# A change to a kernel

A Trainium2 kernel in Tile. Each change is traced through the code before it is run; then its result is given, and at the end why.

## The kernel

This version passes the check below. Parts that the changes do not touch are left out, as marked.

~~~python
from contextlib import ExitStack, nullcontext
import concourse.bass as bass
import concourse.tile as tile
from concourse import mybir
from concourse.masks import make_identity
from concourse._compat import with_exitstack
F32 = mybir.dt.float32
F32R = mybir.dt.float32r
I32 = mybir.dt.int32
U32 = mybir.dt.uint32
AF = mybir.ActivationFunctionType
ALU = mybir.AluOpType
AX = mybir.AxisListType
PSUM = bass.MemoryType.PSUM
DRAM = bass.MemoryType.DRAM
D = 256
H = 16
HD = 16
S = 1024
E = 8
HID = 352
# ... lines 22 to 31 stand in the diff
    nc = tc.nc
    NB = x.shape[0]
    NT = NB * S
    T = NT // 128
    NG = 2 * NT // GRP + E - 1
    def f32(a):
        return a.bitcast(F32) if a.dtype == F32R else a
    def dma(out, in_):
        return nc.sync.dma_start(out=f32(out), in_=f32(in_))
    const = ctx.enter_context(tc.tile_pool(name="const", bufs=1))
    sb = ctx.enter_context(tc.tile_pool(name="sb", bufs=2))
    ps = ctx.enter_context(tc.tile_pool(name="ps", bufs=2, space=PSUM))
# ... lines 44 to 50 stand in the diff
    xtd = [dr.tile([128, 2, 2, S], F32R, name=f"xtd{b}") for b in range(NB)]
    xsd = dr.tile([NG * GRP, D], F32, name="xsd")
    yd = dr.tile([NG * GRP, D], F32, name="yd")
    ident = const.tile([128, 128], F32, name="ident")
    make_identity(nc, ident)
    bqk = const.tile([128, 2, 2], F32, name="bqk")
    dma(out=bqk[:, 0, :], in_=bq.rearrange("(c p) -> p c", p=128))
    dma(out=bqk[:, 1, :], in_=bk.rearrange("(c p) -> p c", p=128))
    bvb = const.tile([128, D], F32, name="bvb")
    dma(out=bvb, in_=bv.partition_broadcast(128))
    bob = sb.tile([128, D], F32, tag="tanh", bufs=2, name="bob")
    dma(out=bob, in_=bo.partition_broadcast(128))
    def split(hi, lo, src):
# ... lines 64 to 74 stand in the diff
        dma(out=wqkv[i], in_=wt)
    wo = const.tile([128, 2, 4, D], F32R, name="wo")
    wos = sb.tile([128, 4, D], F32, tag="nat", bufs=2, name="wos")
    nc.vector.memset(wos, 0.0)
    for j in range(4):
        dma(out=wos[32 * j:32 * j + HD],
                          in_=Wo.rearrange("(g j d) n -> j d g n", j=4, d=HD)[j])
    split(wo[:, 0], wo[:, 1], wos)
    qst = [const.tile([128, S], F32R, name=f"qst{i}") for i in range(NSLOT)]
    kst = [const.tile([128, S], F32R, name=f"kst{i}") for i in range(NSLOT)]
    slope = const.tile([1, 2 * H], F32, name="slope")
    sl = const.tile([1, H], F32, name="sl")
    for h in range(H):
        nc.vector.memset(sl[:, h:h + 1], 1.0 / 2.0 ** (h / H))
    sl2 = slope.rearrange("o (h t) -> o h t", t=2)
    shi = const.tile([1, H], F32R, name="shi")
    nc.scalar.copy(shi, sl)
    nc.vector.tensor_copy(sl2[:, :, 0], shi.bitcast(F32))
    nc.vector.tensor_tensor(sl2[:, :, 1], sl, shi.bitcast(F32), ALU.subtract)
    qext = dr.tile([2 * H, S], F32R, name="qext")
    qes = sb.tile([2 * H, S], F32R, tag="nat", bufs=2, name="qes")
    onerow = sb.tile([1, 512], F32, tag="t", bufs=3, name="onerow")
    nc.vector.memset(onerow, 1.0)
    for hf in range(2):
        p = gen_bank([2 * H, 512], "slp")
        nc.tensor.matmul(p, slope, onerow, start=True, stop=True)
        nc.scalar.copy(qes[:, hf * 512:(hf + 1) * 512], p)
    dma(out=qext[:, :], in_=qes)
    posi = sb.tile([1, S], I32, tag="nat", bufs=2, name="posi")
    nc.gpsimd.iota(posi, pattern=[[1, S]], base=1 - S, channel_multiplier=0)
    pos = sb.tile([1, 2, S], F32R, tag="nat", bufs=2, name="pos")
    nc.vector.tensor_copy(pos[:, 0], posi)
    nc.vector.memset(pos[:, 1].bitcast(F32), 1.0)
    for i in range(NSLOT):
        for j in range(2):
            r = 64 * j + 48
            for e in range(4):
                dma(out=kst[i][r + e:r + e + 1], in_=pos[:, e // 2])
    vt = [const.tile([128, 8, H, HD + 1], F32, name=f"vt{i}") for i in range(2)]
    for v in vt:
        nc.gpsimd.memset(v[:, :, :, HD], 1.0)
    logits = const.tile([128, T, E], F32, name="logits")
    slots = const.tile([128, 2, T], U32, name="slots")
    prob = const.tile([128, 2, T], F32, name="prob")
    gexp = const.tile([1, NG], I32, name="gexp")
    def transpose_split(src, name):
        xt = sb.tile([128, 2, 2, GRP], F32R, tag="xT", bufs=3, name=name)
        p = gen_bank([128, 2, GRP], "tp")
        for c in range(2):
            for k in range(2):
                nc.tensor.transpose(p[:, c, k * 128:(k + 1) * 128],
                                    src[:, k, c * 128:(c + 1) * 128], ident)
# ... lines 127 to 165 stand in the diff
                    for (pa, pb) in PARTS:
                        nc.tensor.matmul(p, wg[:, pa, c], xtt[:, pb, c], start=n == 0, stop=n == 5)
# ... lines 168 to 228 stand in the diff
    def load_slot(t):
        if t >= 8 * NB:
            return
        b, s = divmod(t, 8)
        m, s = divmod(s, 4)
        for qk, dst in ((0, qst[t % NSLOT]), (1, kst[t % NSLOT])):
            nat = nats[b, m, qk]
            for j in range(2):
                h = 2 * s + j
                for r, part in enumerate((0, 1, 0) if qk == 0 else (0, 0, 1)):
                    r0 = 64 * j + HD * r
                    dma(out=dst[r0:r0 + HD], in_=nat[HD * h:HD * h + HD, part])
                if qk == 0:
                    hh = 8 * m + h
# ... lines 243 to 260 stand in the diff
        nc.scalar.copy(hl[:, 0], p)
        nc.vector.tensor_tensor(hl[:, 1], p, hl[:, 0].bitcast(F32), ALU.subtract)
        md = dr.tile([2, 32, 128], F32R, tag="md", bufs=2, name="md")
        dma(out=md.rearrange("r q t -> q r t"), in_=hl)
# ... lines 265 to 354 stand in the diff
        buf = [bt[:, i].rearrange("p (t e) -> p t e", e=E) for bt in big for i in range(3)]
        L = logits
        smt = sb.tile([128, 4, T], F32, tag="t", bufs=3, name="smt")
        sm = [smt[:, i] for i in range(4)]
        m1, m2, i1, r1 = sm
        ei = sb.tile([128, E], I32, tag="rei", bufs=1, name="ei")
        nc.gpsimd.iota(ei, pattern=[[1, E]], base=0, channel_multiplier=0)
        ef = sb.tile([128, E], F32, tag="ref", bufs=1, name="ef")
        nc.vector.tensor_copy(ef, ei)
        em = sb.tile([128, E], F32, tag="rem", bufs=1, name="em")
        nc.vector.tensor_scalar(em, ef, -float(E), None, ALU.add)
        def eb(t):
            return t.unsqueeze(1).to_broadcast([128, T, E])
        def tb(t):
            return t.unsqueeze(2).to_broadcast([128, T, E])
        oh1, oh2, L2, w, cum, u = buf
        def argtop(src, m, oh):
            nc.vector.tensor_reduce(m, src, AX.X, ALU.max)
            nc.vector.tensor_tensor(w, src, tb(m), ALU.is_equal)
            nc.vector.tensor_tensor(w, w, eb(em), ALU.mult)
            nc.vector.tensor_reduce(i1, w, AX.X, ALU.min)
            nc.vector.tensor_tensor(oh, eb(em), tb(i1), ALU.is_equal)
        argtop(L, m1, oh1)
        nc.vector.scalar_tensor_tensor(L2, oh1, -3.0e38, L, ALU.mult, ALU.add)
        argtop(L2, m2, oh2)
        nc.vector.tensor_tensor(m2, m2, m1, ALU.subtract)
        nc.scalar.activation(m2, m2, AF.Exp)
        nc.vector.tensor_scalar(m1, m2, 1.0, None, ALU.add)
        nc.vector.reciprocal(prob[:, 0], m1)
        nc.vector.tensor_tensor(prob[:, 1], m2, prob[:, 0], ALU.mult)
        nc.vector.tensor_tensor(w, oh1, oh2, ALU.add)
        upper = sb.tile([128, 128], F32, tag="h1", bufs=3, name="upper")
        nc.gpsimd.memset(upper, 1.0)
        nc.gpsimd.affine_select(out=upper, in_=upper, pattern=[[1, 128]], compare_op=ALU.is_gt,
                                fill=0.0, base=0, channel_multiplier=-1)
        ones = sb.tile([128, 128], F32, tag="h1", bufs=3, name="ones")
# ... lines 391 to 397 left out
        step = 1
        while step < T:
# ... lines 400 to 402 left out
            step *= 2
        cnt = sb.tile([128, E], I32, tag="rc", bufs=1, name="cnt")
        nc.vector.tensor_scalar(cnt, a[:, T - 1], float(GRP - 1), None, ALU.add)
        nc.vector.tensor_scalar(cnt, cnt, ~(GRP - 1), None, ALU.bitwise_and)
        end = sb.tile([128, 2, E], F32, tag="rend", bufs=1, name="end")
        pad = sb.tile([128, E], F32, tag="rpad", bufs=1, name="pad")
        nc.vector.tensor_copy(pad, cnt)
        nc.vector.tensor_copy(end[:, 0], pad)
        ea, eo = end[:, 0], end[:, 1]
        for step in (1, 2, 4):
            nc.vector.tensor_copy(eo[:, 0:step], ea[:, 0:step])
            nc.vector.tensor_tensor(eo[:, step:], ea[:, step:], ea[:, :E - step], ALU.add)
            ea, eo = eo, ea
        nc.vector.tensor_tensor(eo, ea, pad, ALU.subtract)
        nc.vector.tensor_tensor(c, a, tot.rearrange("p (t e) -> p t e", e=E), ALU.subtract)
        nc.vector.tensor_tensor(c, c, pre.rearrange("p (t e) -> p t e", e=E), ALU.add)
        nc.vector.tensor_tensor(c, c, eb(eo), ALU.add)
        for i, oh in enumerate((oh1, oh2)):
            nc.vector.tensor_tensor(w, c, oh, ALU.mult)
            nc.vector.tensor_reduce(r1, w, AX.X, ALU.add)
            nc.vector.tensor_copy(slots[:, i], r1)
        gi = sb.tile([1, NG], I32, tag="rgi", bufs=1, name="gi")
        nc.gpsimd.iota(gi, pattern=[[GRP, NG]], base=0, channel_multiplier=0)
        gf = sb.tile([1, NG], F32, tag="rgf", bufs=1, name="gf")
        nc.vector.tensor_copy(gf, gi)
        ge = sb.tile([1, NG, E], F32, tag="oh", bufs=1, name="ge")
        nc.vector.tensor_tensor(ge, gf.unsqueeze(2).to_broadcast([1, NG, E]),
                                ea[0:1].unsqueeze(1).to_broadcast([1, NG, E]), ALU.is_ge)
        nc.vector.tensor_reduce(gf, ge, AX.X, ALU.add)
# ... lines 432 to 603 stand in the diff
        'L0_ffn_W3', 'L0_ffn_Ws1', 'L0_ffn_Ws2', 'L0_ffn_Ws3']
def kernel(**inputs):
    import numpy as _np
    import concourse.bacc as _bacc
    import concourse.tile as _tile
    from concourse import mybir as _mybir
    from concourse.bass_utils import run_bass_kernel_spmd as _run
    nc = _bacc.Bacc("TRN2", target_bir_lowering=False, num_devices=1)
    arrays, args = {}, []
    for name in _INS:
        a = _np.ascontiguousarray(inputs[name])
        arrays[f"in_{name}_dram"] = a
        args.append(nc.dram_tensor(f"in_{name}_dram", a.shape, _mybir.dt.from_np(a.dtype), kind="ExternalInput").ap())
    args.append(nc.dram_tensor("out_0_dram", inputs['L0_attn_x'].shape, F32, kind="ExternalOutput").ap())
# ... lines 618 to 621 left out
~~~

## The check

Each version is built for the chip and then run in the instruction-level simulator with its race detector on. The run must end, and the outputs must be finite and agree with the reference within bounds. A version can fail by a data race, a semaphore race, a deadlock, NaN or inf, wrong values, a read of memory that it has not written, or a refusal by the build. The simulator fills memory that was never written with NaN and refuses most reads of bytes that still belong to an earlier tile. Tile gives a tile its slot at its first write; tiles of one tag take their slots in the order in which the code first writes them, while other ready work may be reordered; a deadlock over slots is found when the kernel is built.

## Change 1, to the kernel above

~~~diff
--- before.py
+++ after.py
@@ -22,10 +22,12 @@
 GRP = 256
 EPS = 1e-5
 BLK = ((0, 128), (128, 128), (256, 96))
-W1O, W2O, W3O, WCOLS = 0, 2 * HID, 4 * HID, 4 * HID + 3 * D
+W1O, W2O, W3O = 0, 2 * HID, 4 * HID
 PARTS = ((0, 0), (1, 0), (0, 1))
 KROWS = 50
 NSLOT = 5
+XSB = 3
+EB = 6
 @with_exitstack
 def block_kernel(ctx: ExitStack, tc, x, Wq, bq, Wk, bk, Wv, bv, Wo, bo,
                  Wg, W1, W2, W3, Ws1, Ws2, Ws3, out):
@@ -44,7 +46,8 @@
     dr = ctx.enter_context(tc.tile_pool(name="dr", bufs=1, space=DRAM))
     def gen_bank(shape, name):
         return ps.tile(shape, F32, tag="gen", bufs=3, name=name)
-    wd = dr.tile([E + 2, 128, 2 * WCOLS], F32R, name="wd")
+    w12d = dr.tile([E + 2, 128, 2 * W3O], F32R, name="w12d")
+    w3d = dr.tile([E + 2, 128, 6 * D], F32R, name="w3d")
     wqkv = dr.tile([3, 128, 2, 2, D], F32R, name="wqkv")
     base = [dr.tile([128, 8, D], F32, name=f"base{b}") for b in range(NB)]
     xhd = [dr.tile([128, 8, D], F32, name=f"xhd{b}") for b in range(NB)]
@@ -64,11 +67,11 @@
         nc.scalar.copy(hi, src)
         nc.vector.tensor_tensor(lo, src, hi.bitcast(F32), ALU.subtract)
     wg = const.tile([128, 2, 2, E], F32R, name="wg")
-    st = sb.tile([128, 2, E], F32, tag="xs", bufs=3, name="wgs")
+    st = sb.tile([128, 2, E], F32, tag="xs", bufs=XSB, name="wgs")
     dma(out=st, in_=Wg.rearrange("(c p) e -> p c e", p=128))
     split(wg[:, 0], wg[:, 1], st)
     for i, w in enumerate((Wq, Wk, Wv)):
-        st = sb.tile([128, 2, D], F32, tag="xs", bufs=3, name="wst")
+        st = sb.tile([128, 2, D], F32, tag="xs", bufs=XSB, name="wst")
         dma(out=st, in_=w.rearrange("(c p) n -> p c n", p=128))
         wt = sb.tile([128, 2, 2, D], F32R, tag="xT", bufs=3, name="wt")
         split(wt[:, 0], wt[:, 1], st)
@@ -127,39 +130,51 @@
         nc.scalar.copy(xt[:, 0], p)
         nc.vector.tensor_tensor(xt[:, 1], p, xt[:, 0].bitcast(F32), ALU.subtract)
         return xt
-    def norm(b):
+    def ln_half(b, q):
         xb = x[b].rearrange("(t p) d -> p t d", p=128)
-        for q in range(2):
-            nt = sb.tile([128, 2, 4, D], F32, tag="wb", bufs=2, name="ln")
-            xt, xh = nt[:, 0], nt[:, 1]
-            dma(out=xt, in_=xb[:, 4 * q:4 * q + 4])
-            stats = sb.tile([128, 4, 6], F32, tag="lns", bufs=2, name="stats")
-            mv = sb.tile([128, 4, 2], F32, tag="lnm", bufs=2, name="mv")
-            for k in range(4):
-                nc.vector.bn_stats(stats[:, k], xt[:, k])
-                nc.vector.bn_aggr(mv[:, k], stats[:, k])
-            ve = sb.tile([128, 4], F32, tag="ln1", bufs=2, name="ve")
-            nc.vector.tensor_scalar(ve, mv[:, :, 1], EPS, None, ALU.add)
-            sd = sb.tile([128, 4], F32, tag="ln2", bufs=2, name="sd")
-            nc.scalar.activation(sd, ve, AF.Sqrt)
-            r = sb.tile([128, 4], F32, tag="ln3", bufs=2, name="r")
-            nc.vector.reciprocal(r, sd)
-            w = sb.tile([128, 4], F32, tag="ln4", bufs=2, name="w")
-            nc.vector.tensor_tensor(w, r, r, ALU.mult)
-            nc.vector.tensor_tensor(w, w, ve, ALU.mult)
-            nc.vector.tensor_scalar(w, w, -0.5, 1.5, ALU.mult, ALU.add)
-            nc.vector.tensor_tensor(r, r, w, ALU.mult)
-            for k in range(4):
-                nc.vector.tensor_scalar(xh[:, k], xt[:, k], mv[:, k, 0:1], r[:, k:k + 1],
-                                        ALU.subtract, ALU.mult)
-            nc.gpsimd.tensor_tensor(xt, xt, bob.unsqueeze(1).to_broadcast([128, 4, D]), ALU.add)
-            dma(out=base[b][:, 4 * q:4 * q + 4], in_=xt)
-            dma(out=xhd[b][:, 4 * q:4 * q + 4], in_=xh)
-            for k in range(2):
-                u = 2 * q + k
-                xtt = transpose_split(xh[:, 2 * k:2 * k + 2], "xtt")
+        nt = sb.tile([128, 2, 4, D], F32, tag="w12", bufs=2, name="ln")
+        xt, xh = nt[:, 0], nt[:, 1]
+        dma(out=xt, in_=xb[:, 4 * q:4 * q + 4])
+        stats = sb.tile([128, 4, 6], F32, tag="lns", bufs=2, name="stats")
+        mv = sb.tile([128, 4, 2], F32, tag="lnm", bufs=2, name="mv")
+        for k in range(4):
+            nc.vector.bn_stats(stats[:, k], xt[:, k])
+            nc.vector.bn_aggr(mv[:, k], stats[:, k])
+        ve = sb.tile([128, 4], F32, tag="ln1", bufs=2, name="ve")
+        nc.vector.tensor_scalar(ve, mv[:, :, 1], EPS, None, ALU.add)
+        sd = sb.tile([128, 4], F32, tag="ln2", bufs=2, name="sd")
+        nc.scalar.activation(sd, ve, AF.Sqrt)
+        r = sb.tile([128, 4], F32, tag="ln3", bufs=2, name="r")
+        nc.vector.reciprocal(r, sd)
+        w = sb.tile([128, 4], F32, tag="ln4", bufs=2, name="w")
+        nc.vector.tensor_tensor(w, r, r, ALU.mult)
+        nc.vector.tensor_tensor(w, w, ve, ALU.mult)
+        nc.vector.tensor_scalar(w, w, -0.5, 1.5, ALU.mult, ALU.add)
+        nc.vector.tensor_tensor(r, r, w, ALU.mult)
+        for k in range(4):
+            nc.vector.tensor_scalar(xh[:, k], xt[:, k], mv[:, k, 0:1], r[:, k:k + 1],
+                                    ALU.subtract, ALU.mult)
+        nc.gpsimd.tensor_tensor(xt, xt, bob.unsqueeze(1).to_broadcast([128, 4, D]), ALU.add)
+        dma(out=base[b][:, 4 * q:4 * q + 4], in_=xt)
+        dma(out=xhd[b][:, 4 * q:4 * q + 4], in_=xh)
+        return xh
+    def norm(batches):
+        p1 = p2 = None
+        todo = [(b, u) for b in batches for u in range(4)] + [None, None]
+        xh = None
+        for it in todo:
+            n1 = n2 = None
+            if it is not None:
+                b, u = it
+                if u % 2 == 0:
+                    xh = ln_half(b, u // 2)
+                    yield 1
+                xtt = transpose_split(xh[:, 2 * (u % 2):2 * (u % 2) + 2], "xtt")
                 dma(out=xtd[b][:, :, :, u * GRP:(u + 1) * GRP], in_=xtt)
-                yield 900
+                n1 = (xtt, 8 * b + 2 * u)
+                yield 860
+            if p1 is not None:
+                xtt, t0 = p1
                 p = gen_bank([E, GRP], "lgp")
                 n = 0
                 for c in range(2):
@@ -168,61 +183,64 @@
                         n += 1
                 lg = sb.tile([E, GRP], F32, tag="h1", bufs=3, name="lg")
                 nc.scalar.copy(lg, p)
-                p2 = gen_bank([128, 2, E], "lgt")
+                n2 = (lg, t0)
+                yield 700
+            if p2 is not None:
+                lg, t0 = p2
+                p = gen_bank([128, 2, E], "lgt")
                 for m in range(2):
-                    nc.tensor.transpose(p2[:, m], lg[:, m * 128:(m + 1) * 128], ident[:E, :E])
-                t0 = b * 8 + 2 * u
-                nc.vector.tensor_copy(logits[:, t0:t0 + 2], p2)
-                yield 900
+                    nc.tensor.transpose(p[:, m], lg[:, m * 128:(m + 1) * 128], ident[:E, :E])
+                nc.vector.tensor_copy(logits[:, t0:t0 + 2], p)
+                yield 120
+            p1, p2 = n1, n2
     nats = {}
     def project(b, m):
-        xh = []
         for hf in range(2):
-            t = sb.tile([128, 2, 2, 512], F32R, tag="xTb", bufs=2, name="xtb")
-            dma(out=t, in_=xtd[b][:, :, :, hf * 512:(hf + 1) * 512])
-            xh.append(t)
-        for qk in range(2):
-            w = sb.tile([128, 2, 2, 128], F32R, tag="xs", bufs=3, name="wqk")
-            dma(out=w, in_=wqkv[qk][:, :, :, m * 128:(m + 1) * 128])
-            nat = sb.tile([128, 2, S], F32R, tag="nat", bufs=2, name="nat")
-            for hf in range(2):
+            xh = sb.tile([128, 2, 2, 512], F32R, tag="xTb", bufs=1, name="xtb")
+            dma(out=xh, in_=xtd[b][:, :, :, hf * 512:(hf + 1) * 512])
+            hs = slice(hf * 512, (hf + 1) * 512)
+            for qk in range(2):
+                if hf == 0:
+                    nats[b, m, qk] = sb.tile([128, 2, S], F32R, tag="nat", bufs=2, name="nat")
+                nat = nats[b, m, qk]
+                w = sb.tile([128, 2, 2, 128], F32R, tag="xs", bufs=XSB, name="wqk")
+                dma(out=w, in_=wqkv[qk][:, :, :, m * 128:(m + 1) * 128])
                 p = gen_bank([128, 512], "qp")
                 n = 0
                 for c in range(2):
                     for (pa, pb) in PARTS:
-                        nc.tensor.matmul(p, w[:, pa, c], xh[hf][:, pb, c],
-                                         start=n == 0, stop=n == 5)
+                        nc.tensor.matmul(p, w[:, pa, c], xh[:, pb, c], start=n == 0, stop=n == 5)
                         n += 1
                 t = sb.tile([128, 512], F32, tag="t", bufs=3, name="qf")
                 nc.vector.tensor_scalar(t, p, bqk[:, qk, m:m + 1],
                                         HD ** -0.5 if qk == 0 else 1.0, ALU.add, ALU.mult)
-                hs = slice(hf * 512, (hf + 1) * 512)
                 nc.scalar.copy(nat[:, 0, hs], t)
                 nc.gpsimd.tensor_tensor(nat[:, 1, hs], t, nat[:, 0, hs].bitcast(F32),
                                         ALU.subtract)
-            yield 2600
-            nats[b, m, qk] = nat
-        load_slot(8 * b + 4 * m)
-        if m == 0:
+                if hf == 1 and qk == 1:
+                    load_slot(8 * b + 4 * m)
+                yield 1310
+            if m == 1:
+                continue
             wv = sb.tile([128, 2, 2, D], F32R, tag="xT", bufs=3, name="wvt")
             dma(out=wv, in_=wqkv[2])
             v = vt[b % 2]
-            for kp in range(4):
+            for kp in range(2):
                 p = gen_bank([128, 2, D], "vp")
                 for k in range(2):
                     kb = 2 * kp + k
-                    xx = xh[kb // 4]
                     n = 0
                     for c in range(2):
                         for (pa, pb) in PARTS:
-                            nc.tensor.matmul(
-                                p[:, k], xx[:, pa, c, (kb % 4) * 128:(kb % 4 + 1) * 128],
-                                wv[:, pb, c], start=n == 0, stop=n == 5)
+                            nc.tensor.matmul(p[:, k], xh[:, pa, c, kb * 128:(kb + 1) * 128],
+                                             wv[:, pb, c], start=n == 0, stop=n == 5)
                             n += 1
+                k0 = 4 * hf + 2 * kp
                 nc.vector.tensor_tensor(
-                    v[:, 2 * kp:2 * kp + 2, :, 0:HD], p.rearrange("p k (h d) -> p k h d", d=HD),
+                    v[:, k0:k0 + 2, :, 0:HD], p.rearrange("p k (h d) -> p k h d", d=HD),
                     bvb.rearrange("p (h d) -> p h d", d=HD).unsqueeze(1).to_broadcast([128, 2, H, HD]),
                     ALU.add)
+            yield 2620
     def stack(b, g, h):
         i = (8 * b + 2 * g + h // 2) % NSLOT
         return qst[i], kst[i], 64 * (h % 2)
@@ -243,18 +261,21 @@
                     dma(out=dst[64 * j + 48:64 * j + 50], in_=qext[2 * hh:2 * hh + 2])
     def rowmax(b, g):
         mx = sb.tile([128, 2, 4, 8], F32, tag="mx", bufs=2, name="mx")
-        for h in range(4):
-            q, k, r0 = stack(b, g, h)
+        for s in range(2):
             for qb in range(8):
                 for hf in range(2):
-                    p = ps.tile([128, 512], F32, tag="mx", bufs=2, name="mxp")
-                    nc.tensor.matmul(p, q[r0:r0 + KROWS, qb * 128:(qb + 1) * 128],
-                                     k[r0:r0 + KROWS, hf * 512:(hf + 1) * 512],
-                                     start=True, stop=True)
-                    nc.vector.tensor_reduce(mx[:, hf, h, qb:qb + 1], p, AX.X, ALU.max, negate=True)
-                    yield 1
+                    for h in (2 * s, 2 * s + 1):
+                        q, k, r0 = stack(b, g, h)
+                        p = ps.tile([128, 512], F32, tag="mx", bufs=2, name="mxp")
+                        nc.tensor.matmul(p, q[r0:r0 + KROWS, qb * 128:(qb + 1) * 128],
+                                         k[r0:r0 + KROWS, hf * 512:(hf + 1) * 512],
+                                         start=True, stop=True)
+                        nc.vector.tensor_reduce(mx[:, hf, h, qb:qb + 1], p, AX.X, ALU.max,
+                                                negate=True)
+                    yield 432
         nm = sb.tile([128, 32], F32, tag="nm", bufs=2, name="nm")
         nc.vector.tensor_tensor(nm.rearrange("p (h q) -> p h q", q=8), mx[:, 0], mx[:, 1], ALU.min)
+        yield 0
         p = gen_bank([32, 128], "nmt")
         nc.tensor.transpose(p, nm, ident)
         hl = sb.tile([32, 2, 128], F32R, tag="nmr", bufs=2, name="nmr")
@@ -265,90 +286,90 @@
         for h in range(4):
             q, k, r0 = stack(b, g, h)
             dma(out=q[r0 + 50:r0 + 52], in_=md[:, 8 * h:8 * h + 8].rearrange("r q t -> r (q t)"))
+        yield 210
     acc_of = {}
     o = ps.tile([128, 512], F32, tag="pv", bufs=1, name="o")
     nc.vector.memset(o, 0.0)
-    def attend(b, g):
-        v = vt[b % 2]
+    on = const.tile([128, 16, 32], F32, name="on")
+    nc.gpsimd.memset(on, 0.0)
+    def scores(b, g, qh, kb, h):
+        q, k, r0 = stack(b, g, h)
+        p = ps.tile([128, 512], F32, tag="st", bufs=2, name="st")
+        nc.tensor.matmul(p, k[r0:r0 + KROWS + 2, kb * 128:(kb + 1) * 128],
+                         q[r0:r0 + KROWS + 2, qh * 512:(qh + 1) * 512],
+                         start=True, stop=True)
+        e = sb.tile([128, 512], F32, tag="e", bufs=EB, name="e")
+        nc.scalar.activation(e, p, AF.Exp)
+        return e
+    def values(b, g, qh, kb, es):
+        for h in range(4):
+            nc.tensor.matmul(o[32 * h:32 * h + HD + 1], vt[b % 2][:, kb, 4 * g + h], es[h],
+                             start=kb == 0, stop=kb == 7, tile_position=(0, 32 * h))
+    def normalize(b, g, qh):
+        ot = sb.tile([128, 16, 32], F32, tag="t", bufs=3, name="ot")
+        nc.vector.transpose(ot.rearrange("p k t -> p (k t)"), o)
+        rc = sb.tile([128, 16], F32, tag="rc16", bufs=2, name="rcp")
+        nc.vector.reciprocal(rc, ot[:, :, HD])
+        nc.vector.tensor_tensor(on[:, :, 0:HD], ot[:, :, 0:HD],
+                                rc.unsqueeze(2).to_broadcast([128, 16, HD]), ALU.mult)
+        on2 = sb.tile([128, 512], F32, tag="t", bufs=3, name="on2")
+        nc.vector.transpose(on2, on.rearrange("p k t -> p (k t)"))
+        oh = sb.tile([128, 2, 512], F32R, tag="oh", bufs=1, name="oh")
+        nc.scalar.copy(oh[:, 0], on2)
+        nc.gpsimd.tensor_tensor(oh[:, 1], on2, oh[:, 0].bitcast(F32), ALU.subtract)
+        return oh
+    def outproj(b, g, qh, oh, tp):
+        if g == 0 and tp == 0:
+            acc_of[b, qh] = sb.tile([128, 4, D], F32, tag="acc", bufs=2, name="acc")
+        a = acc_of[b, qh]
+        p = gen_bank([128, 2, D], "op")
+        for k in range(2):
+            t0 = (2 * tp + k) * 128
+            for n, (pa, pb) in enumerate(PARTS):
+                nc.tensor.matmul(p[:, k], oh[:, pa, t0:t0 + 128], wo[:, pb, g],
+                                 start=n == 0, stop=n == 2)
+        at = a[:, 2 * tp:2 * tp + 2]
         if g == 0:
-            for qh in range(2):
-                acc_of[b, qh] = sb.tile([128, 4, D], F32, tag="acc", bufs=2, name="acc")
-        for qh in range(2):
-            def pv(kb, es):
-                for h in range(4):
-                    hh = 4 * g + h
-                    nc.tensor.matmul(o[32 * h:32 * h + HD + 1], v[:, kb, hh], es[h],
-                                     start=kb == 0, stop=kb == 7, tile_position=(0, 32 * h))
-            prev = None
-            for kb in range(8):
-                es = []
-                for h in range(4):
-                    q, k, r0 = stack(b, g, h)
-                    p = ps.tile([128, 512], F32, tag="st", bufs=2, name="st")
-                    nc.tensor.matmul(p, k[r0:r0 + KROWS + 2, kb * 128:(kb + 1) * 128],
-                                     q[r0:r0 + KROWS + 2, qh * 512:(qh + 1) * 512],
-                                     start=True, stop=True)
-                    e = sb.tile([128, 512], F32, tag="e", bufs=5, name="e")
-                    nc.scalar.activation(e, p, AF.Exp)
-                    es.append(e)
-                    if h == 1 and prev is not None:
-                        pv(kb - 1, prev)
-                prev = es
-                yield
-            pv(7, prev)
-            dn = sb.tile([128, 512], F32, tag="t", bufs=3, name="dn")
-            nc.vector.stream_shuffle(dn, o, [16] * 32)
-            nc.vector.reciprocal(dn, dn)
-            on = sb.tile([128, 512], F32, tag="t", bufs=3, name="on")
-            nc.vector.tensor_tensor(on, o, dn, ALU.mult)
-            oh = sb.tile([128, 2, 512], F32R, tag="oh", bufs=1, name="oh")
-            nc.scalar.copy(oh[:, 0], on)
-            nc.gpsimd.tensor_tensor(oh[:, 1], on, oh[:, 0].bitcast(F32), ALU.subtract)
-            a = acc_of[b, qh]
-            for tp in range(2):
-                p = gen_bank([128, 2, D], "op")
-                for k in range(2):
-                    t0 = (2 * tp + k) * 128
-                    for n, (pa, pb) in enumerate(PARTS):
-                        nc.tensor.matmul(p[:, k], oh[:, pa, t0:t0 + 128], wo[:, pb, g],
-                                         start=n == 0, stop=n == 2)
-                at = a[:, 2 * tp:2 * tp + 2]
-                if g == 0:
-                    nc.vector.tensor_copy(at, p)
-                    continue
-                nc.vector.tensor_tensor(at, at, p, ALU.add)
-                if g == 3:
-                    t0 = 4 * qh + 2 * tp
-                    bs = sb.tile([128, 2, D], F32, tag="xs", bufs=3, name="bsa")
-                    dma(out=bs, in_=base[b][:, t0:t0 + 2])
-                    nc.gpsimd.tensor_tensor(bs, bs, at, ALU.add)
-                    dma(out=target(b, t0)[:, t0:t0 + 2], in_=bs)
-    half_done = set()
+            nc.vector.tensor_copy(at, p)
+            return
+        nc.vector.tensor_tensor(at, at, p, ALU.add)
+        if g == 3:
+            t0 = 4 * qh + 2 * tp
+            bs = sb.tile([128, 2, D], F32, tag="xs", bufs=XSB, name="bsa")
+            dma(out=bs, in_=base[b][:, t0:t0 + 2])
+            nc.gpsimd.tensor_tensor(bs, bs, at, ALU.add)
+            dma(out=target(b, t0)[:, t0:t0 + 2], in_=bs)
+    parts_left = {}
     def target(b, t0):
-        if (b, t0) in half_done:
-            return outv[b]
-        half_done.add((b, t0))
-        return base[b]
+        n = parts_left.setdefault((b, t0), 3) - 1
+        parts_left[b, t0] = n
+        return base[b] if n else outv[b]
     outv = [out[b].rearrange("(t p) d -> p t d", p=128) for b in range(NB)]
+    def w12_tile(name):
+        return sb.tile([128, 2, W3O], F32R, tag="w12", bufs=2, name=name)
+    def w3_tile(name):
+        return sb.tile([128, 2, 3 * D], F32R, tag="w3", bufs=2, name=name)
+    def flat(t):
+        return t.rearrange("p t n -> p (t n)")
     def prep(e):
         if e < E:
             srcs = (W1[e], W2[e], W3[e])
         else:
-            o = (e - E) * HID
-            srcs = (Ws1[:, o:o + HID], Ws2[:, o:o + HID], Ws3[o:o + HID])
-        wb = sb.tile([128, 2, WCOLS], F32R, tag="wb", bufs=2, name="wbp")
-        for o, w in ((W1O, srcs[0]), (W2O, srcs[1])):
+            c0 = (e - E) * HID
+            srcs = (Ws1[:, c0:c0 + HID], Ws2[:, c0:c0 + HID], Ws3[c0:c0 + HID])
+        wb = w12_tile("w12p")
+        for c0, w in ((W1O, srcs[0]), (W2O, srcs[1])):
             st = sb.tile([128, 2, HID], F32, tag="hhl", bufs=2, name="wst")
             dma(out=st, in_=w.rearrange("(c p) n -> p c n", p=128))
-            st = st.rearrange("p c n -> p (c n)")
-            split(wb[:, 0, o:o + 2 * HID], wb[:, 1, o:o + 2 * HID], st)
+            split(wb[:, 0, c0:c0 + 2 * HID], wb[:, 1, c0:c0 + 2 * HID], flat(st))
+        dma(out=w12d[e], in_=flat(wb))
+        wb = w3_tile("w3p")
         st = sb.tile([128, 3, D], F32, tag="hhl", bufs=2, name="wst3")
         nc.gpsimd.memset(st[96:128, 2], 0.0)
         dma(out=st[:, 0:2], in_=srcs[2][0:256].rearrange("(c p) n -> p c n", p=128))
         dma(out=st[0:96, 2], in_=srcs[2][256:HID])
-        st = st.rearrange("p c n -> p (c n)")
-        split(wb[:, 0, W3O:], wb[:, 1, W3O:], st)
-        dma(out=wd[e], in_=wb.rearrange("p t n -> p (t n)"))
+        split(wb[:, 0], wb[:, 1], flat(st))
+        dma(out=w3d[e], in_=flat(wb))
     def route():
         n = T * E
         big = [sb.tile([128, 3, n], F32, tag="hhl", bufs=2, name=f"rt{i}") for i in range(2)]
@@ -432,172 +453,301 @@
         nc.vector.tensor_scalar(gf, gf, float(E - 1), None, ALU.min)
         nc.vector.tensor_copy(gexp, gf)
     def scatter():
-        for t in range(T):
-            xr = sb.tile([128, D], F32, tag="h1", bufs=3, name="xr")
-            dma(out=xr, in_=xhd[t // 8][:, t % 8])
-            for i in range(2):
-                ins = nc.gpsimd.indirect_dma_start(
-                    out=xsd[:, :],
-                    out_offset=bass.IndirectOffsetOnAxis(ap=slots[:, i, t:t + 1], axis=0),
-                    in_=xr, in_offset=None)
-                if t or i:
-                    tc.declare_no_dep(ins.ins, group="scatter", reason="each slot is one token's")
-                tc.add_to_no_dep_group("scatter", ins.ins)
-            if t % 4 == 3:
-                yield 1
-    def hidden(xt, wb, hh):
-        for n, (o, m) in enumerate(BLK):
-            p = gen_bank([128, 2, GRP], "ab")
-            for i, wo_ in enumerate((W1O, W2O)):
-                k = 0
-                for c in range(2):
-                    for (pa, pb) in PARTS:
-                        w0 = wo_ + c * HID + o
-                        nc.tensor.matmul(p[:m, i], wb[:, pa, w0:w0 + m], xt[:, pb, c],
-                                         start=k == 0, stop=k == 5)
-                        k += 1
-            t = sb.tile([128, GRP], F32, tag="tanh", bufs=2, name="th")
-            nc.scalar.activation(t[:m], p[:m, 0], AF.Tanh, scale=0.5)
-            nc.vector.scalar_tensor_tensor(t[:m], t[:m], 1.0, p[:m, 0], ALU.add, ALU.mult)
-            h = sb.tile([128, GRP], F32, tag="h1", bufs=3, name="h")
-            nc.vector.scalar_tensor_tensor(h[:m], t[:m], 0.5, p[:m, 1], ALU.mult, ALU.mult)
-            nc.scalar.copy(hh[:m, 0, n], h[:m])
-            nc.gpsimd.tensor_tensor(hh[:m, 1, n], h[:m], hh[:m, 0, n].bitcast(F32), ALU.subtract)
-            yield 1300
-    def down(p, hh, wb, first, last):
-        for k in range(2):
-            for n, (o, m) in enumerate(BLK):
-                for i, (pa, pb) in enumerate(PARTS):
-                    w0 = W3O + n * D
-                    nc.tensor.matmul(p[:, k], hh[:m, pa, n, k * 128:(k + 1) * 128],
-                                     wb[:m, pb, w0:w0 + D],
-                                     start=first and k == 0 and n == 0 and i == 0,
-                                     stop=last and k == 1 and n == 2 and i == 2)
-            yield 1000
+        for t in range(0, T, 2):
+            xr = sb.tile([128, 2, D], F32, tag=f"gy{t // 2 % 2}", bufs=1, name="xr")
+            dma(out=xr, in_=xhd[t // 8][:, t % 8:t % 8 + 2])
+            for k in range(2):
+                for i in range(2):
+                    ins = nc.gpsimd.indirect_dma_start(
+                        out=xsd[:, :],
+                        out_offset=bass.IndirectOffsetOnAxis(ap=slots[:, i, t + k:t + k + 1], axis=0),
+                        in_=xr[:, k], in_offset=None)
+                    if t or k or i:
+                        tc.declare_no_dep(ins.ins, group="scatter", reason="each slot is one token's")
+                    tc.add_to_no_dep_group("scatter", ins.ins)
+            yield
+    def hidden(xt, w, hh, n):
+        c0, m = BLK[n]
+        p = gen_bank([128, 2, GRP], "ab")
+        for i, wo_ in enumerate((W1O, W2O)):
+            k = 0
+            for c in range(2):
+                for (pa, pb) in PARTS:
+                    w0 = wo_ + c * HID + c0
+                    nc.tensor.matmul(p[:m, i], w[:, pa, w0:w0 + m], xt[:, pb, c],
+                                     start=k == 0, stop=k == 5)
+                    k += 1
+        t = sb.tile([128, GRP], F32, tag="tanh", bufs=2, name="th")
+        nc.scalar.activation(t[:m], p[:m, 0], AF.Tanh, scale=0.5)
+        nc.vector.scalar_tensor_tensor(t[:m], t[:m], 1.0, p[:m, 0], ALU.add, ALU.mult)
+        h = sb.tile([128, GRP], F32, tag="h1", bufs=3, name="h")
+        nc.vector.scalar_tensor_tensor(h[:m], t[:m], 0.5, p[:m, 1], ALU.mult, ALU.mult)
+        nc.scalar.copy(hh[:m, 0, n], h[:m])
+        nc.gpsimd.tensor_tensor(hh[:m, 1, n], h[:m], hh[:m, 0, n].bitcast(F32), ALU.subtract)
+        return 1310
+    def hh_tile():
+        return sb.tile([128, 2, 3, GRP], F32R, tag="hhl", bufs=2, name="hh")
+    def down(p, hh, w, k, first, last):
+        for n, (c0, m) in enumerate(BLK):
+            for i, (pa, pb) in enumerate(PARTS):
+                nc.tensor.matmul(p[:, k], hh[:m, pa, n, k * 128:(k + 1) * 128],
+                                 w[:m, pb, n * D:(n + 1) * D],
+                                 start=first and k == 0 and n == 0 and i == 0,
+                                 stop=last and k == 1 and n == 2 and i == 2)
+        return 980
     def experts():
         last = []
-        def load(g):
-            wb = sb.tile([128, 2, WCOLS], F32R, tag="wb", bufs=2, name="wb")
+        w12, w3, xs, xts, hhs = {}, {}, {}, {}, {}
+        def load(g, dst, src, t):
+            if g >= NG:
+                return
             with tc.issue_after(last[0]) if last else nullcontext():
                 e = nc.sync.value_load(gexp[0:1, g:g + 1], min_val=0, max_val=E - 1)
-                last[:] = [dma(out=wb.rearrange("p t n -> p (t n)"),
-                               in_=wd[bass.ds(e, 1)].rearrange("o p n -> (o p) n")).ins]
-            xs = sb.tile([128, 2, D], F32, tag="xs", bufs=3, name="xs")
-            dma(out=xs, in_=xsd[g * GRP:(g + 1) * GRP].rearrange("(k p) d -> p k d", p=128))
-            return wb, xs
-        def up(g, wb, xs):
-            xt = transpose_split(xs, "xt")
-            yield 900
-            hh = sb.tile([128, 2, 3, GRP], F32R, tag="hhl", bufs=2, name="hh")
-            yield from hidden(xt, wb, hh)
-            return hh
-        def fin(g, wb, hh):
+                last[:] = [dma(out=flat(t), in_=src[bass.ds(e, 1)].rearrange("o p n -> (o p) n")).ins]
+            dst[g] = t
+        def load_x(g):
+            if g < NG:
+                xs[g] = sb.tile([128, 2, D], F32, tag="xs", bufs=XSB, name="xs")
+                dma(out=xs[g], in_=xsd[g * GRP:(g + 1) * GRP].rearrange("(k p) d -> p k d", p=128))
+        def down_out(g):
             p = gen_bank([128, 2, D], "yp")
-            yield from down(p, hh, wb, True, True)
-            y = sb.tile([128, 2, D], F32, tag="xs", bufs=3, name="y")
+            for k in range(2):
+                yield down(p, hhs[g], w3[g], k, True, True)
+            y = sb.tile([128, 2, D], F32, tag="xs", bufs=XSB, name="y")
             nc.scalar.copy(y, p)
             dma(out=yd[g * GRP:(g + 1) * GRP].rearrange("(k p) d -> p k d", p=128), in_=y)
+        for g in range(2):
+            load_x(g)
+            load(g, w12, w12d, w12_tile("w12"))
+            load(g, w3, w3d, w3_tile("w3"))
+        xts[0] = transpose_split(xs[0], "xt")
+        yield 860
         for g in range(NG):
-            wb, xs = load(g)
-            hh = yield from up(g, wb, xs)
-            yield from fin(g, wb, hh)
-    shared_w = []
-    def shared(b):
-        if not shared_w:
-            for e in (E, E + 1):
-                wb = sb.tile([128, 2, WCOLS], F32R, tag="wb", bufs=2, name="wbs")
-                dma(out=wb.rearrange("p t n -> p (t n)"), in_=wd[e])
-                shared_w.append(wb)
-        for u in range(4):
-            xt = sb.tile([128, 2, 2, GRP], F32R, tag="xT", bufs=3, name="xtu")
-            dma(out=xt, in_=xtd[b][:, :, :, u * GRP:(u + 1) * GRP])
-            gy = []
-            for i in range(2):
-                gt = sb.tile([128, 2, D], F32, tag=f"gy{i}", bufs=1, name="gt")
-                for k in range(2):
-                    t = b * 8 + 2 * u + k
-                    nc.gpsimd.indirect_dma_start(
-                        out=gt[:, k], out_offset=None, in_=yd[:, :],
-                        in_offset=bass.IndirectOffsetOnAxis(ap=slots[:, i, t:t + 1], axis=0))
-                gy.append(gt)
-            p = None
-            for i in range(2):
-                hh = sb.tile([128, 2, 3, GRP], F32R, tag="hhl", bufs=2, name="hhs")
-                yield from hidden(xt, shared_w[i], hh)
-                if p is None:
-                    p = gen_bank([128, 2, D], "ysp")
-                yield from down(p, hh, shared_w[i], i == 0, i == 1)
-            bs = sb.tile([128, 2, D], F32, tag="xs", bufs=3, name="bs")
-            dma(out=bs, in_=base[b][:, 2 * u:2 * u + 2])
-            nc.vector.tensor_tensor(bs, bs, p, ALU.add)
+            hhs[g] = hh_tile()
+            yield hidden(xts[g], w12[g], hhs[g], 0)
+            if g > 0:
+                yield from down_out(g - 1)
+                if g + 1 < NG:
+                    load(g + 1, w3, w3d, w3_tile("w3"))
+            load_x(g + 2)
+            if g + 1 < NG:
+                xts[g + 1] = transpose_split(xs[g + 1], "xt")
+                yield 860
+            yield hidden(xts[g], w12[g], hhs[g], 1)
+            yield hidden(xts[g], w12[g], hhs[g], 2)
+            if g + 2 < NG:
+                load(g + 2, w12, w12d, w12_tile("w12"))
+        yield from down_out(NG - 1)
+    def combine(b, u, bs):
+        gy = []
+        for i in range(2):
+            gt = sb.tile([128, 2, D], F32, tag=f"gy{i}", bufs=1, name="gt")
+            for k in range(2):
+                t = b * 8 + 2 * u + k
+                nc.gpsimd.indirect_dma_start(
+                    out=gt[:, k], out_offset=None, in_=yd[:, :],
+                    in_offset=bass.IndirectOffsetOnAxis(ap=slots[:, i, t:t + 1], axis=0))
+            gy.append(gt)
+        def end():
             for i in range(2):
                 for k in range(2):
                     t = b * 8 + 2 * u + k
                     nc.vector.scalar_tensor_tensor(bs[:, k], gy[i][:, k], prob[:, i, t:t + 1],
                                                    bs[:, k], ALU.mult, ALU.add)
+        return end
+    def load_base(b, u):
+        bs = sb.tile([128, 2, D], F32, tag="xs", bufs=XSB, name="bs")
+        dma(out=bs, in_=base[b][:, 2 * u:2 * u + 2])
+        return bs
+    def shared(batches, with_experts):
+        w12, w3 = [], []
+        for e in (E, E + 1):
+            w12.append(w12_tile("w12s"))
+            dma(out=flat(w12[-1]), in_=w12d[e])
+            w3.append(w3_tile("w3s"))
+            dma(out=flat(w3[-1]), in_=w3d[e])
+        todo = [(b, u) for b in batches for u in range(4)]
+        xts = {}
+        def load_xt(i):
+            if i < len(todo):
+                b, u = todo[i]
+                xts[i] = sb.tile([128, 2, 2, GRP], F32R, tag="xT", bufs=3, name="xtu")
+                dma(out=xts[i], in_=xtd[b][:, :, :, u * GRP:(u + 1) * GRP])
+        def finish(b, u, p, hh):
+            for k in range(2):
+                yield down(p, hh, w3[1], k, False, True)
+            bs = load_base(b, u)
+            end = combine(b, u, bs) if with_experts else None
+            nc.vector.tensor_tensor(bs, bs, p, ALU.add)
+            if end:
+                end()
+                target(b, 2 * u)
             dma(out=target(b, 2 * u)[:, 2 * u:2 * u + 2], in_=bs)
-    late = NB - 3
-    ffn_order = list(range(max(late, 0), NB)) + list(range(late))
-    def drain(gen):
-        for _ in gen:
-            pass
+        load_xt(0)
+        last = None
+        for i, (b, u) in enumerate(todo):
+            load_xt(i + 1)
+            ha = hh_tile()
+            yield hidden(xts[i], w12[0], ha, 0)
+            if last:
+                yield from finish(*last)
+            yield hidden(xts[i], w12[0], ha, 1)
+            yield hidden(xts[i], w12[0], ha, 2)
+            hb = hh_tile()
+            yield hidden(xts[i], w12[1], hb, 0)
+            p = gen_bank([128, 2, D], "ysp")
+            for k in range(2):
+                yield down(p, ha, w3[0], k, True, False)
+            yield hidden(xts[i], w12[1], hb, 1)
+            yield hidden(xts[i], w12[1], hb, 2)
+            last = (b, u, p, hb)
+        yield from finish(*last)
+    def only_experts(batches):
+        for b in batches:
+            for u in range(4):
+                bs = load_base(b, u)
+                combine(b, u, bs)()
+                dma(out=target(b, 2 * u)[:, 2 * u:2 * u + 2], in_=bs)
+                yield 1
     zt = sb.tile([128, 4, D], F32, tag="acc", bufs=2, name="zt")
     nc.gpsimd.memset(zt, 0.0)
     zr = NG * GRP // 128
     zv = xsd.rearrange("(p r) d -> p r d", p=128)
-    for r in range(0, zr, 4):
-        n = min(4, zr - r)
-        dma(out=zv[:, r:r + n], in_=zt[:, :n])
-    drain(norm(0))
+    early = list(range(min(2, NB - 1)))
+    rest = [b for b in range(NB) if b not in early]
+    rest = rest[-3:] + rest[:-3]
+    def filler():
+        yield from norm([0])
+        yield None
+        for r in range(0, zr, 4):
+            n = min(4, zr - r)
+            dma(out=zv[:, r:r + n], in_=zt[:, :n])
+        ns = norm(range(1, NB))
+        for e in range(E + 2):
+            prep(e)
+            yield 1
+            for _ in range(10):
+                c = next(ns, None)
+                if c is not None:
+                    yield c
+        yield from ns
+        route()
+        yield 1
+        sc = scatter()
+        if early:
+            for c in shared(early, False):
+                yield c
+                next(sc, None)
+        for _ in sc:
+            pass
+        yield from experts()
+        yield from only_experts(early)
+        yield from shared(rest, True)
+    def drain(gen):
+        for _ in gen:
+            pass
+    norms = (NB - 1) * 4 * 1700
+    total = norms + NG * 6800 + NB * 4 * 11800 + NB * 16 * 1300 + (2 * NB - 1) * 5240 + NB * 5240
+    total += NB * 64 * (8 * 216 + 940)
+    fl = filler()
+    for c in fl:
+        if c is None:
+            break
     drain(project(0, 0))
     for t in range(1, 4):
         load_slot(t)
-    drain(rowmax(0, 0))
-    def filler():
-        for e in range(E + 2):
-            prep(e)
-            yield 1
-        for b in range(1, NB):
-            yield from norm(b)
-        route()
-        yield 1
-        yield from scatter()
-        yield from experts()
-        for b in ffn_order:
-            yield from shared(b)
-    total = (NB - 1) * 4 * 1800 + NG * 6800 + NB * 4 * 11800
-    units = NB * 64
-    fl = filler()
-    spent = 0.0
-    done = False
-    n = 0
-    for b in range(NB):
-        for g in range(4):
-            if g < 3:
-                mg = rowmax(b, g + 1)
-            else:
-                mg = rowmax(b + 1, 0) if b + 1 < NB else iter(())
-            pg = iter(())
+    if NB == 1:
+        drain(fl)
+    units = [(b, g, qh, kb) for b in range(NB) for g in range(4) for qh in range(2) for kb in range(8)]
+    spent = [0.0]
+    soon = []
+    done = [False]
+    def fill(until):
+        while spent[0] < until:
+            c = None if done[0] else next(fl, None)
+            if c is None:
+                done[0] = True
+                return
+            spent[0] += c
+    def step(gen):
+        c = next(gen, None)
+        if c is not None:
+            spent[0] += c
+        return c is not None
+    mg = rowmax(0, 0)
+    k = 0
+    while step(mg):
+        k += 1
+        if k % 2 == 0:
+            fill(spent[0] + 800)
+    spent[0] = 0.0
+    pg = mg = iter(())
+    prev = None
+    tail_wait = [0]
+    for n, (b, g, qh, kb) in enumerate(units):
+        if qh == 0 and kb == 0:
             if g == 0:
                 pg = project(b, 1)
             elif g == 2 and b + 1 < NB:
                 pg = project(b + 1, 0)
-            for u, _ in enumerate(attend(b, g)):
-                for _ in range(4):
-                    next(mg, None)
-                if u % 4 == 1:
-                    next(pg, None)
-                n += 1
-                while not done and spent < total * n / units:
-                    c = next(fl, None)
+            if g < 3:
+                mg = rowmax(b, g + 1)
+            elif b + 1 < NB:
+                mg = rowmax(b + 1, 0)
+        u = 8 * qh + kb
+        t0 = total * n / len(units)
+        t1 = total * (n + 1) / len(units)
+        es = [scores(b, g, qh, kb, h) for h in range(2)]
+        spent[0] += 432
+        if prev is not None:
+            values(*prev)
+            spent[0] += 940
+            if prev[3] == 7:
+                oh = normalize(*prev[:3])
+                for tp in range(2):
+                    soon.append((n + 1, lambda a=prev[:3], oh=oh, tp=tp: outproj(*a, oh, tp), 650))
+        def some_max(k):
+            for _ in range(k):
+                if not tail_wait[0]:
+                    c = next(mg, None)
                     if c is None:
-                        done = True
-                        break
-                    spent += c
+                        return
+                    spent[0] += c
+                    if c == 0:
+                        tail_wait[0] = n + 1
+                elif n >= tail_wait[0]:
+                    if not step(mg):
+                        return
+        if u == 0:
+            tail_wait = [0]
+        some_max(1 + (u % 2))
+        for w in [w for w in soon if w[0] <= n][:1]:
+            soon.remove(w)
+            w[1]()
+            spent[0] += w[2]
+        fill((t0 + t1) / 2)
+        es += [scores(b, g, qh, kb, h) for h in (2, 3)]
+        spent[0] += 432
+        some_max(1)
+        for w in [w for w in soon if w[0] <= n][:1]:
+            soon.remove(w)
+            w[1]()
+            spent[0] += w[2]
+        if u >= 1:
+            step(pg)
+        fill(t1)
+        prev = (b, g, qh, kb, es)
+        if u == 15:
             drain(pg)
             drain(mg)
             for t in ((5, 6), (7,), (9, 10), (11,))[g]:
                 load_slot(8 * b + t)
+    values(*prev)
+    oh = normalize(*prev[:3])
+    for w in soon:
+        w[1]()
+    for tp in range(2):
+        outproj(*prev[:3], oh, tp)
     drain(fl)
 _INS = ['L0_attn_x', 'L0_attn_Wq', 'L0_attn_bq', 'L0_attn_Wk', 'L0_attn_bk', 'L0_attn_Wv',
         'L0_attn_bv', 'L0_attn_Wo', 'L0_attn_bo', 'L0_ffn_Wg', 'L0_ffn_W1', 'L0_ffn_W2',
~~~

### Trace

1. Hunks in order.
- Constants: `WCOLS` goes; `XSB = 3` and `EB = 6` come.
- DRAM: `wd` becomes `w12d` (2816 columns) and `w3d` (1536 columns).
- `norm` becomes `ln_half` plus a three-stage pipeline. Tags w12, xT, h1, gen.
- `project`: loop order swapped, xTb bufs 2 to 1, nat tiles made at `hf == 0`.
- `rowmax`: heads interleaved, `yield 0` before the tail.
- `attend` becomes `scores`, `values`, `normalize`, `outproj`. New const tile `on`, tags rc16, e, t, oh.
- `target` counts three parts. `prep` fills two tiles.
- `scatter` moves to tags gy0/gy1. `experts` and `shared` are pipelined, with tags w12, w3, xs, xT, hhl. `only_experts` is new.
- The main loop and pacing are rewritten.

2. Space. The old wb was 2·2176·4 = 17408 B, twice 34816. Now w12 takes 2·1408·4 = 11264, twice 22528, and w3 takes 6144, twice 12288, which is again 34816. The ln tile needs 8192 and fits a w12 slot. xTb gives back 8192; e adds 2048, `on` 2048, rc16 128. Use falls. PSUM stays at gen 3 + mx 2 + st 2 + pv 1 = 8 banks.

3. `normalize`. Does the double transpose give the right layout? The 32x32 blocks put `o[32h+d, 32k+t]` at `ot[32h+t, k, d]`, so `ot[:, :, HD]` is each token's denominator, since vt column HD is 1.0. The product fills `on[:, :, 0:HD]`; columns 16 to 31 come from `nc.gpsimd.memset(on, 0.0)`. The second transpose restores row 32h+d. The first reads rows 17 to 31 of each quadrant of `o`; `nc.vector.memset(o, 0.0)` wrote them, and an M = 17 matmul leaves inactive partitions' data untouched, as the Trainium skill's PSUM page says. One PSUM input per instruction, fp32 throughout, both dims multiples of 32; the GpSimd subtract sees only SBUF.

4. Tag e, bufs 6. At a middle unit the previous four tiles are live while `scores` for h = 0, 1 writes two more: six. `values(*prev)` then frees four before h = 2, 3. No slot waits on a later consumer.

5. Tag oh, bufs 1. `normalize` runs at unit n and `outproj` at n+1 (`soon.append((n + 1, ...))`), both tp pieces in that unit's two places. The next `normalize` is at n+8. But `fill` may call `route()` in between, and its `ge` uses tag oh. Can that cycle? `ge` would wait for the outproj matmuls. Those read `oh` and `wo` and need a gen bank. Work coded between them includes early shared work, which reads xtd, w12d and w3d, not `gexp`; its gen tiles drain without `ge`. Other ready work may pass `ge`, so the graph has no cycle, only a delay.

6. `norm` slots. xtt of unit i is written, then unit i-1's is consumed by `lgp`: two live, and wvt makes three of three. lg: two live of three in h1. The ln tile lives over u and u+1, and prep's w12p takes the second w12 slot; the next `ln_half` comes after the last transpose of the old xh. The two `None` entries flush both stages, so every logits column is written: t0 = 8b+2u covers 0, 2, 4, 6 in each batch.

7. Is xtd[b] written in code order before `project(b, 0)`? project(1,0) starts at n = 32. The initial rowmax has 32 + 2 yields, so 17 fills of at least 800 each. One norm batch costs about 4·1680 = 6720, so batch 1 is traced before the loop starts. Taking NB = 4 as an example, a unit's allowance is about 5070 against some 2900 to 4200 of attention work, leaving enough for later batches.

8. `project`. Both nat tiles live until their `load_slot` calls. project(b,1) runs in g = 0, after slot 8b+3 was loaded from nats[b,0] (end of the previous g = 3, or the prologue). project(b+1,0) in g = 2 comes after slot 7's load at the end of g = 1. `load_slot(8b+4)` targets ring index (8b+4)%5 while g = 0 uses slots 8b..8b+1 and rowmax 8b+2..8b+3: five distinct. V blocks use `k0 = 4*hf + 2*kp`, giving 0, 2, 4, 6, with local kb 0 to 3 in the half: correct. xTb with one slot is refilled after the half's V matmuls in code.

9. `rowmax`. Two heads write two separate mx tiles, so two row tiles never share a bank. 34 yields against 40 offered steps; `yield 0` sets `tail_wait`, and `drain(mg)` at u = 15 finishes the rest before the next group's scores read rows 50 and 51. `step` tests for None, so a cost of 0 does not stop it.

10. `experts`. First trip: xs 0, 1 and w12, w3 for 0, 1 are loaded; hidden(0); `load_x(2)`; transpose of xs[1]; w12[2] after the last hidden(0). g = 1: `down_out(0)`, then w3[2] into the slot of w3[0]. Last: no further loads, `down_out(NG - 1)`. hhs holds g-1 and g: two of two. xs holds at most two, and y, wqk or bsa pass through the third and free themselves. `issue_after(last[0])` chains loads in code order, each written after the last consumer of the slot it takes, so the chain is acyclic.

11. `shared`. ha is written while the former hb is live; finish frees hb; the new hb then takes its slot. The ysp bank is held over several yields, leaving two gen banks. `down` starts only at k = 0, and the k = 1 half then finds cleared bits and overwrites. The early call keeps both w12 and w3 slots, but norm and prep are already done, and experts allocate after its last `finish`.

12. Does `target` count right? Late batches: attention 1, shared 2 (one discarded): three. Early: attention 1, shared 1, only_experts 1: three. The call that reaches 0 writes `outv`. Each load_base to store stretch has no yield, so no read-modify-write of base is split in code order, and Tile orders the DRAM accesses.

13. Remaining places. zt shares tag acc with two slots; its stores are traced in the first `fill`, before acc_of[0,1] needs the slot. xr in gy0/gy1 matches gt's shape, and combine comes after scatter. The None yielded by `filler` is taken by the prologue loop, and scatter's bare yields are not forwarded, so `fill` does not stop early. bob keeps one tanh slot until norm ends, before any th.

14. Weighing: no fault was found. The riskiest new access is the block transpose of `o` straight from PSUM, closed by `nc.vector.memset(o, 0.0)` for the unwritten rows; next is `ge` against a pending `oh`, which resolves because outproj needs nothing from `ge`. A leftover doubt is a slot deadlock under the builder's ordering. The forecast is a pass.

Verdict before the run: it passes the check (chance of passing: 77 in 100).

### Result

The version passed the check.

## Why change 1 passed

A near version read memory that it had not written, or went out of bounds:

~~~text
RuntimeError: Attempt to read data for sbuf tensor qst0_139 (id: 20) accessed memory that's uninitialized
~~~

From that version to this one:

~~~diff
--- before.py
+++ after.py
@@ -218,4 +218,6 @@
                 nc.gpsimd.tensor_tensor(nat[:, 1, hs], t, nat[:, 0, hs].bitcast(F32),
                                         ALU.subtract)
+                if hf == 1 and qk == 1:
+                    load_slot(8 * b + 4 * m)
                 yield 1310
             if m == 1:
@@ -682,5 +684,4 @@
     pg = mg = iter(())
     prev = None
-    loaded = set()
     tail_wait = [0]
     for n, (b, g, qh, kb) in enumerate(units):
@@ -694,5 +695,4 @@
             elif b + 1 < NB:
                 mg = rowmax(b + 1, 0)
-            tail = False
         u = 8 * qh + kb
         t0 = total * n / len(units)
@@ -735,6 +735,5 @@
             spent[0] += w[2]
         if u >= 1:
-            if not step(pg) and u < 15:
-                pass
+            step(pg)
         fill(t1)
         prev = (b, g, qh, kb, es)
@@ -744,7 +743,4 @@
             for t in ((5, 6), (7,), (9, 10), (11,))[g]:
                 load_slot(8 * b + t)
-        if g in (0, 2) and u < 15 and (b, g) not in loaded and (b + (g == 2), 1 if g == 0 else 0, 1) in nats and u >= 10:
-            loaded.add((b, g))
-            load_slot(8 * b + 4 + (4 if g == 2 else 0))
     values(*prev)
     oh = normalize(*prev[:3])
~~~

The easiest place to break was the first pair of heads. Only the `t` in `range(1, 4)` is loaded explicitly in the prologue, and `rowmax(0, 0)` then reads `qst[0]` through `stack`, since (8·0 + 0) % 5 = 0. Slot 0 must therefore come from inside `project(0, 0)`. The line `load_slot(8 * b + 4 * m)` under `if hf == 1 and qk == 1` supplies it, with b = m = 0. It stands after the copy and subtract of the second half of the k tile, so both `nat` tiles are complete when they are read.

The near version had no such call. Its replacement sat in the unit loop, needed `u >= 10`, and loaded 8b + 4 or 8b + 8, never 0; it also ran after `rowmax(0, 0)`. Its message names `qst0_139` as read uninitialised. That fits the first matmul of `rowmax`, which takes `q[r0:r0 + KROWS, ...]`; the reading instruction is likely this one, as the message does not name it. `kst` rows 48 to 51 of each half are filled from `pos`, but no printed line other than `load_slot` fills `qst` before that read.

The deciding rule comes from the code and the message: a slot must be loaded before its first reader is written. The pass settles nothing about the chip.

The trace in hindsight. The forecast was right. Step 8 came nearest: it checked the ring distance for `load_slot(8b+4)` and the life of the nat tiles. It never asked who loads slot 0 before `rowmax(0, 0)`, the risk the near version met.

False in step 7: "some 2900 to 4200 of attention work". At u = 15 it is 864 + 940 = 1804, and at u = 3 of g = 2, with V work, 1804 + 1296 + 2620 = 5720. Also "project(1,0) starts at n = 32": it is created there, but `if u >= 1` makes its first step n = 33. Neither changes the conclusion.

The doubt in steps 5 and 14 about a slot deadlock is settled by the pass. NB = 4 in step 7 was assumed; the shape is not printed.

To carry over. When a load moves between a generator and the loop that drives it, list every caller, including a prologue that drains the generator before the loop, and check that each ring slot, slot 0 first, is loaded before its first reader.
